# A change to a kernel

A Trainium2 kernel in Tile for eight cores. Each change is traced through the code before it is run; then its result is given, and at the end why.

## The inputs

From the reference program:

~~~python
kernel_name = 'mk_adj_resnorm_d2_adj_r2_6adcec'
_drawn_inputs = setup_float32
def setup_float32(seed: int=0):
    np.random.seed(seed)
    _w = jnp.asarray
    def _rec_inputs():
        import jax
        import jax.numpy as jnp
        _gk = jax.random.key(0)
        x = -0.0002928 + 1 * jax.random.normal(jax.random.fold_in(_gk, 1), (8192, 128), jnp.float32)
        _a = jax.random.bernoulli(jax.random.fold_in(_gk, 2), 0.000488281, (8192, 8192))
        _a = jnp.logical_or(_a, jnp.eye(8192, dtype=bool))
        _af = _a.astype(jnp.float32)
        _af = _af * jax.random.uniform(jax.random.fold_in(_gk, 3), (8192, 8192), jnp.float32, 0.05, 6.10351e-05)
        adj = _af
        return (x, adj)
    x, adj = _rec_inputs()
    def _L0_gnn_setup():
        import jax, jax.numpy as jnp
        import numpy as np
        N_NODES = 8192
        D_FEAT = 128
        key = jax.random.key(0)
        k1, k2, k3, k4 = jax.random.split(key, 4)
        X = jax.random.normal(k1, (N_NODES, D_FEAT), dtype=jnp.float32)
        A_hat = jax.random.uniform(k2, (N_NODES, N_NODES), dtype=jnp.float32) / N_NODES
        w = jax.random.uniform(k3, (N_NODES,), dtype=jnp.float32)
        W_agg = jax.random.normal(k4, (D_FEAT, D_FEAT), dtype=jnp.float32) / np.sqrt(D_FEAT)
        return {'X': X, 'A_hat': A_hat, 'w': w, 'W_agg': W_agg}
    _L0_gnn_all = _L0_gnn_setup()
    _L0_gnn_in = {k: v for k, v in _L0_gnn_all.items() if k in ('w', 'W_agg')}
    del _L0_gnn_all
    def _L1_gnn_setup():
        import jax, jax.numpy as jnp
        import numpy as np
        N = 8192
        F_IN = 128
        F_OUT = 128
        EPS = 0.0001
        key = jax.random.key(0)
        k1, k2, k3 = jax.random.split(key, 3)
        features = jax.random.normal(k1, (N, F_IN), dtype=jnp.float32)
        adj = jax.random.uniform(k2, (N, N), dtype=jnp.float32)
        limit = float(np.sqrt(6.0 / (F_IN + F_OUT)))
        weight = jax.random.uniform(k3, (F_IN, F_OUT), dtype=jnp.float32, minval=-limit, maxval=limit)
        return {'features': features, 'adj': adj, 'weight': weight}
    _L1_gnn_all = _L1_gnn_setup()
    _L1_gnn_in = {k: v for k, v in _L1_gnn_all.items() if k in ('weight',)}
    del _L1_gnn_all
    return {'x': x, 'adj': adj, 'L0_gnn_w': _L0_gnn_in['w'], 'L0_gnn_W_agg': _L0_gnn_in['W_agg'], 'L1_gnn_weight': _L1_gnn_in['weight']}
def setup_float32(seed=0):
    import zlib
    import numpy as np
    out = dict(_drawn_inputs(seed))
    spreads = {}
    factors = {}
    for name, (base, spread) in spreads.items():
        noise = np.random.default_rng([zlib.crc32(name.encode()), seed]).standard_normal(out[name].shape)
        drawn = base * np.exp(spread * noise) if base else spread * noise
        out[name] = jnp.asarray(drawn.astype(out[name].dtype))
    for name, factor in factors.items():
        out[name] = (out[name] * factor).astype(out[name].dtype)
    return out
def setup_inputs():
    return {k: jnp.asarray(v).astype(jnp.bfloat16) for k, v in setup_float32(0).items()}
~~~

## The kernel

This version passes the check below.

~~~python
from contextlib import ExitStack
import concourse.bass as bass
from concourse import mybir
from concourse.libnrt import PhysicalAddress, logical_to_physical_core_id
F32 = mybir.dt.float32
BF16 = mybir.dt.bfloat16
ACTF = mybir.ActivationFunctionType
ALU = mybir.AluOpType
ENG = mybir.EngineType
NB = 4
NK = 8
NR = 8
P = 128
NSTAGE = 7
def input_shard_spec():
    return {
        "adj": (("core_a", "core_b", "hbm"), None),
        "L0_gnn_w": (("core_a", "core_b", "hbm"),),
    }
class Plan:
    def __init__(self, ahead):
        self.tasks = {}
        self.ahead = ahead
    def add(self, name, eng, dur, deps=(), prio=0, lat=0.0, emit=None):
        self.tasks[name] = dict(eng=eng, dur=dur, deps=list(deps), prio=prio, lat=lat, emit=emit, n=len(self.tasks))
    def order(self):
        done, start, free = {}, {}, {}
        left = dict(self.tasks)
        while left:
            best = {}
            for name, t in left.items():
                if any(d not in done for d in t["deps"]):
                    continue
                ready = max([done[d] for d in t["deps"]], default=0.0)
                if t["eng"] == "dma" and t["prio"] and next(n for n in left if left[n]["eng"] == "dma" and left[n]["prio"]) != name:
                    continue
                best.setdefault(t["eng"], []).append((ready, name))
            pick = None
            for eng, c in best.items():
                f = free.get(eng, 0.0)
                s = max(f, min(r for r, _ in c))
                seen = s
                if eng in self.ahead:
                    urgent = [(left[n]["prio"], max(f, r)) for r, n in c if left[n]["prio"] <= 0 and r <= s + self.ahead[eng]]
                    if urgent:
                        seen = s = min(urgent)[1]
                    else:
                        seen = s + self.ahead[eng]
                name = min((n for r, n in c if r <= s), key=lambda n: (left[n]["prio"], left[n]["n"]))
                if pick is None or (seen, left[name]["n"]) < pick[:2]:
                    pick = (seen, left[name]["n"], name, s)
            name, s = pick[2:]
            t = left.pop(name)
            start[name] = s
            free[t["eng"]] = s + t["dur"]
            done[name] = s + t["dur"] + t["lat"]
        return sorted(start, key=lambda n: (start[n], self.tasks[n]["n"])), start
def kernel(tc, ins, outs):
    nc = tc.nc
    x, adj, wv, W0, W1 = (ins[k] for k in ("x", "adj", "L0_gnn_w", "L0_gnn_W_agg", "L1_gnn_weight"))
    out = outs[0]
    pid = nc.scalar.partition_id()
    x_k = x[:, :].rearrange("(r p e) d -> p r (e d)", r=NR, p=P, e=NK)
    w_k = wv[:].rearrange("(p e) -> p e", p=P, e=NK)
    a_k = adj[:, :].rearrange("(qq ii e) (r q c) -> e qq q ii r c", qq=4, ii=32, e=NK, r=NR, q=4, c=256)
    o_k = out[:, :].rearrange("(r p e) d -> p r e d", r=NR, p=P, e=NK)
    with ExitStack() as es:
        const = es.enter_context(tc.tile_pool(name="const", bufs=1))
        stage = es.enter_context(tc.tile_pool(name="stage", bufs=NSTAGE))
        work = es.enter_context(tc.tile_pool(name="work", bufs=2))
        ps0 = es.enter_context(tc.tile_pool(name="ps0", bufs=2, space=bass.MemoryType.PSUM))
        ps1 = es.enter_context(tc.tile_pool(name="ps1", bufs=1, space=bass.MemoryType.PSUM))
        psw = es.enter_context(tc.tile_pool(name="psw", bufs=2, space=bass.MemoryType.PSUM))
        Xs = const.tile([P, NR, NK, P], BF16, name="Xs")
        Xf = Xs[:].rearrange("p r e d -> p (r e d)")
        X1 = const.tile([P, NK, NR, P], BF16, name="X1")
        At = [const.tile([P, 32, 2, 4, 32], F32, name=f"At{b}") for b in range(NB)]
        w0 = const.tile([P, P], BF16, name="w0")
        w1 = const.tile([P, P], BF16, name="w1")
        w1l = const.tile([P, P], BF16, name="w1l")
        w1e = const.tile([P, P + 1], BF16, name="w1e")
        xo = const.tile([P, NK, P], BF16, name="xo")
        wl = const.tile([P, NK], BF16, name="wl")
        sg = const.tile([P, NK], F32, name="sg")
        sc = const.tile([P, NK], F32, name="sc")
        sel = const.tile([P, 1], F32, name="sel")
        eps = const.tile([P, 1], F32, name="eps")
        dmy = const.tile([P, 1], F32, name="dmy")
        wrm = const.tile([P, 4 * P], BF16, name="wrm")
        x1o = const.tile([P, NK, P], BF16, name="x1o")
        snd = [const.tile([P, P], BF16, name=f"snd{k}") for k in range(NK)]
        osd = [const.tile([P, 2, P], BF16, name=f"osd{b}") for b in range(NB)]
        acc1 = [ps1.tile([P, 2, P], F32, name=f"acc1_{k}") for k in range(NB)]
        nc.vector.memset(eps[:], 1e-5)
        nc.vector.memset(wrm[:], 0.0)
        for k in range(NK):
            nc.gpsimd.memset(snd[k][:, P - 1:P], 1.0)
        nc.gpsimd.iota(sel[:], pattern=[[0, 1]], base=-(P - 1), channel_multiplier=1, allow_small_or_imprecise_dtypes=True)
        nc.gpsimd.dma_start(out=wl[:], in_=w_k)
        nc.gpsimd.dma_start(out=w0[:], in_=W0[:, :])
        cc = es.enter_context(tc.collective(
            replica_groups=[list(range(8))], shared_outs=[X1[:], Xs[:]], sems=2 * NK + 3))
        es.enter_context(tc.manual_schedule(engines={ENG.PE, ENG.DVE, ENG.Activation}))
        def consts():
            nc.scalar.activation(sg[:], wl[:], ACTF.Sigmoid)
            nc.scalar.activation(dmy[:], eps[:], ACTF.Sqrt)
            nc.vector.tensor_scalar(sc[:], sg[:], -1.0, 2.0, op0=ALU.mult, op1=ALU.add)
        def late_consts():
            nc.gpsimd.dma_start(out=w1[:], in_=W1[:, :])
            nc.gpsimd.dma_start(out=w1l[:], in_=W1[P - 1:P, :].broadcast_to([P, P]))
            nc.gpsimd.tensor_sub(w1e[:, :P], w1[:], w1l[:])
            nc.gpsimd.tensor_scalar(w1e[:, P:], sel[:], 0.0, None, op0=ALU.is_equal)
        def moving(b):
            return At[b][:].rearrange("p t c a i -> p t (c a i)").bitcast(BF16).rearrange("p t (i two) -> p t i two", two=2)
        T = {}
        def half(me, j):
            r = 4 * (me % 2) + 2 * j
            return slice(r, r + 2)
        def load_x():
            for arm in tc.SwitchCoreId([ENG.SP]):
                for j in range(2):
                    rr = half(arm.logical % NR, j)
                    nc.sync.dma_start(out=Xs[:, rr].rearrange("p r e d -> p r (e d)"), in_=x_k[:, rr])
        def send_x():
            for arm in tc.SwitchCoreId([ENG.Pool]):
                me = arm.logical % NR
                phys = logical_to_physical_core_id(arm.logical - me + (me ^ 1), arm.node_id_4)
                pa = PhysicalAddress.from_phys(phys, node_id=arm.node_id_4)
                assert arm.pa.phys // 2 == phys // 2
                for j in range(2):
                    part = Xs[:, half(me, j)].rearrange("p r e d -> p (r e d)")
                    cc.remote_dma_fused([bass.RemoteDMATransfer(
                        srcs=[bass.Src(part)],
                        dsts=[bass.Dst(part, rid=pa.rid, pnc=pa.pnc, write_sem=cc.sems[2 * NK + 1 + j].sem)],
                        dma_engine_mask=0xffff)])
            for j in range(2):
                cc.wait_inc(cc.sems[2 * NK + 1 + j], 16, acquire=[Xs[:, 2 * j:2 * j + 2], Xs[:, 4 + 2 * j:6 + 2 * j]])
        def own_x(e0, e1):
            nc.scalar.copy(xo[:, e0:e1].rearrange("p e d -> p (e d)"),
                           Xs[:, bass.ds(pid, 1), e0:e1].rearrange("p r e d -> p (r e d)"))
        def load_a(k, qq):
            st = T["st", k, qq] = stage.tile([P, NR, 256], BF16, name="st")
            for q in range(4):
                nc.sync.dma_start(out=st[32 * q:32 * q + 32], in_=a_k[k, qq, q])
        def transpose(k, qq, h):
            nc.vector.transpose(
                At[k // 2][:, 16 * h:16 * h + 16, k % 2, qq].rearrange("p (r b) i -> p r b i", b=NB),
                T["st", k, qq][:, 4 * h:4 * h + 4].rearrange("p r c -> p (r c)").bitcast(F32).rearrange(
                    "p (r jj b) -> p r b jj", r=4, b=NB))
        def l0(k, h, rs):
            if ("acc", k) not in T:
                T["acc", k] = ps0.tile([P, 8, 64], F32, name="acc0")
            acc = T["acc", k]
            Ab = moving(k // 2)
            c0 = (k % 2) * P + 64 * h
            for r in rs:
                for e in range(NK):
                    nc.tensor.matmul(acc[:, h], Xs[:, r, e], Ab[:, r * 4 + e // 2, c0:c0 + 64, e % 2],
                                     start=(r == 0 and e == 0 and h == 0),
                                     stop=(r == NR - 1 and e == NK - 1), skip_group_check=True)
        def copy0(k):
            y = T["y", k] = work.tile([P, P], BF16, name="y0")
            nc.scalar.copy(y[:], T["acc", k][:, 0:2].rearrange("p h i -> p (h i)"))
        def mmz0(k):
            z = T["z", k] = psw.tile([P, 4 * P], F32, name="z")
            nc.tensor.matmul(z[:, :P], T["y", k][:], w0[:], start=True, stop=True)
        def relu0(k):
            t = T["t", k] = work.tile([P, P], F32, name="t0")
            nc.scalar.activation(t[:], T["z", k][:, :P], ACTF.Relu, scale=sg[:, k:k + 1])
        def stats(h, key, p0=0, p1=P):
            tag = str(key[0])
            st = work.tile([P, 6], F32, name=f"bs{tag}")
            mv = work.tile([P, 2], F32, name=f"mv{tag}")
            nc.vector.bn_stats(st[p0:p1], h[p0:p1])
            nc.vector.bn_aggr(mv[p0:p1], st[p0:p1])
            T[key] = [h, mv]
        def root(key, p0=0, p1=P):
            sd = work.tile([P, 1], F32, name=f"sd{key[0]}")
            nc.scalar.activation(sd[p0:p1], T[key][1][p0:p1, 1:2], ACTF.Sqrt, bias=eps[p0:p1])
            T[key].append(sd)
        def normal(dst, w, key, p0=0, p1=P):
            h, mv, sd = T[key]
            rs = work.tile([P, 1], F32, name=f"rs{key[0]}")
            nc.vector.reciprocal(rs[p0:p1], sd[p0:p1])
            nc.vector.tensor_scalar(dst, h[p0:p1, :w], mv[p0:p1, 0:1], rs[p0:p1], op0=ALU.subtract, op1=ALU.mult)
            T[key].append(rs)
        def ln0(k):
            h_ = work.tile([P, P], F32, name="h0")
            nc.vector.scalar_tensor_tensor(h_[:], xo[:, k], sc[:, k:k + 1], T["t", k][:], op0=ALU.mult, op1=ALU.add)
            stats(h_, (0, k))
        def exch(k):
            h_, mv, sd, rs = T[0, k]
            inc = cc.remote_dma_broadcast_einops(X1[:, k], snd[k][:], remote_sem=cc.sems[k], repeat="R p d -> S p R d")
            nc.gpsimd.tensor_scalar(x1o[:, k], h_[:], mv[:, 0:1], rs[:], op0=ALU.subtract, op1=ALU.mult)
            cc.wait_inc(cc.sems[k], inc, acquire=[X1[:, k]])
        A = lambda n, h: (n, acc1[n][:, h])
        pieces = [(i, 0, P, A(i % 4, i // 4)) for i in range(NK - 1)]
        pieces += [(NK - 1, 0, 64, A(3, 1)), (NK - 1, 64, P, A(1, 0))]
        NI = len(pieces)
        started = set()
        def l1(k, n, a):
            i, p0, p1, (bank, acc) = pieces[n]
            Ab = moving(i // 2)
            c0 = (i % 2) * P
            bank = (bank, n == NI - 1)
            for r in range(NR):
                nc.tensor.matmul(acc[:, a:a + 64], X1[:, k, r], Ab[:, r * 4 + k // 2, c0 + a:c0 + a + 64, k % 2],
                                 start=bank not in started, stop=k == NK - 1 and r == NR - 1, skip_group_check=True)
                started.add(bank)
        def copy1(n):
            i, p0, p1, (_, acc) = pieces[n]
            if ("y1", i) not in T:
                T["y1", i] = work.tile([P, P], BF16, name="y1")
                if p1 < P:
                    nc.scalar.copy(T["y1", i][:, p1:], wrm[:, p1:P])
            nc.scalar.copy(T["y1", i][:, p0:p1], acc[:, p0:p1])
        def mmz1(n):
            i = pieces[n][0]
            z = T["z1", n] = psw.tile([P, 4 * P], F32, name="z")
            nc.tensor.matmul(z[:, :P + 1], T["y1", i][:], w1e[:], start=True, stop=True)
        def recip1(n):
            _, p0, p1, _ = pieces[n]
            rr = T["rr", n] = work.tile([P, 1], F32, name="rr")
            nc.vector.reciprocal(rr[p0:p1], T["z1", n][p0:p1, P:P + 1])
        def relu1(n):
            _, p0, p1, _ = pieces[n]
            t = T["t1", n] = work.tile([P, P], F32, name="t1")
            nc.scalar.activation(t[p0:p1], T["z1", n][p0:p1, :P], ACTF.Relu, scale=T["rr", n][p0:p1])
        def ln1(n):
            i, p0, p1, _ = pieces[n]
            h_ = work.tile([P, P], F32, name="h1")
            nc.vector.scalar_tensor_tensor(h_[p0:p1], T["t1", n][p0:p1], 1e-4, x1o[p0:p1, i], op0=ALU.add, op1=ALU.add)
            stats(h_, (1, n), p0, p1)
        def store(n):
            i, p0, p1, _ = pieces[n]
            b, c = i // 2, i % 2
            if b < NB - 1:
                if c == 0:
                    return
                Ost = Xf[:, 2048 * b:2048 * b + 2048].rearrange("p (r c d) -> p r c d", r=NR, c=2)
                inc = cc.remote_dma_broadcast_einops(Ost, osd[b][:], remote_sem=cc.sems[NK + n], repeat="R p c d -> S p R c d")
                cc.wait_inc(cc.sems[NK + n], inc, acquire=[Ost])
                nc.sync.dma_start(out=o_k[:, :, 2 * b:2 * b + 2].rearrange("p r e d -> p r (e d)"),
                                  in_=Ost.rearrange("p r c d -> p r (c d)"))
                return
            Ost = Xf[:, 2048 * b:2048 * b + 2048].rearrange("p (r c d) -> p r c d", r=NR, c=2)
            mine = Ost[p0:p1, :, c]
            inc = cc.remote_dma_broadcast_einops(mine, osd[b][p0:p1, c], remote_sem=cc.sems[NK + n], repeat="R p d -> S p R d")
            cc.wait_inc(cc.sems[NK + n], inc, acquire=[mine])
            if c == 1:
                for a in range(p0, p1, 32):
                    nc.sync.dma_start(out=o_k[a:a + 32, :, 2 * b:2 * b + 2].rearrange("p r e d -> p r (e d)"),
                                      in_=Ost[a:a + 32].rearrange("p r c d -> p r (c d)"))
        def warm(n):
            for _ in range(n):
                nc.tensor.matmul(acc1[3][:].rearrange("p a i -> p (a i)"), wrm[:, :P], wrm[:, :2 * P], start=True, stop=True)
        load_x()
        send_x()
        warm(64)
        pl = Plan({"dve": 0.45, "pe": 0.05})
        halves = [(k, qq) for k in range(NK) for qq in range(4)]
        loads = [("A", n) for n in range(32)]
        small = {("A", 2): 0.04}
        pl.add("start", "dma", 1.15 + 3.2)
        for j in range(4):
            pl.add(("X", j), "p2p", 7.0 if j == 0 else 1.0 if j == 2 else 0.0)
        for ld in loads:
            deps = [("T", ld[1] - NSTAGE, 1)] if ld[0] == "A" and ld[1] >= NSTAGE else []
            for q in range(3):
                pl.add(ld + (q,), "dma", 0.397 + small.get(ld, 0), deps, prio=1)
            emit = lambda kq=halves[ld[1]]: load_a(*kq)
            pl.add(ld, "dma", 0.397 + small.get(ld, 0), deps, prio=1, lat=1.0)
            pl.add(("I",) + ld, "sp", 0.1, deps, emit=emit)
        pl.add("C", "dve", 0.1, [("X", 0)], emit=consts)
        for j, (e0, e1) in enumerate(((0, 1), (1, 4), (4, 8))):
            pl.add(("O", j), "act", 0.15 + 0.13 * (e1 - e0), [("X", g) for g in range(4)], prio=j, emit=lambda e0=e0, e1=e1: own_x(e0, e1))
        pl.add("W", "pool", 2.0, [("x", 1)], emit=late_consts)
        for n, (k, qq) in enumerate(halves):
            for h in range(2):
                pl.add(("T", n, h), "dve", 0.61, [("A", n)], prio=1, lat=0.12, emit=lambda k=k, qq=qq, h=h: transpose(k, qq, h))
        for k in range(NK):
            for h in range(2):
                for g in range(4):
                    td = [("T", 4 * k + 2 * h + a, c) for c in range(2) for a in range(2) if c <= g // 2 or k == 0]
                    if k == 0:
                        pl.add(("M", k, h, g), "pe", 0.53, td + [("X", g)], prio=1,
                               emit=lambda k=k, h=h, g=g: l0(k, h, [g, g + 4]))
                    elif g % 2:
                        pl.add(("M", k, h, g), "pe", 1.06, td, prio=1,
                               emit=lambda k=k, h=h, g=g: l0(k, h, range(2 * g - 2, 2 * g + 2)))
            md = [m for m in pl.tasks if m[0] == "M" and m[1] == k]
            pl.add(("c0", k), "act", 0.36, md, lat=0.18, emit=lambda k=k: copy0(k))
            pl.add(("z0", k), "pe", 0.07, [("c0", k)], lat=0.2, emit=lambda k=k: mmz0(k))
            pl.add(("r0", k), "act", 0.25, [("z0", k), "C"], lat=0.2, emit=lambda k=k: relu0(k))
            pl.add(("n0", k), "dve", 0.8, [("r0", k), ("O", 0 if k < 1 else 1 if k < 4 else 2)], lat=0.2, emit=lambda k=k: ln0(k))
            pl.add(("q0", k), "act", 0.19, [("n0", k)], lat=0.14, emit=lambda k=k: root((0, k)))
            pl.add(("e0", k), "dve", 0.46, [("q0", k)], lat=0.0, emit=lambda k=k: normal(snd[k][:, :P - 1], P - 1, (0, k)))
            pl.add(("x", k), "pool", 0.1, [("e0", k)], lat=1.4, emit=lambda k=k: exch(k))
            pl.add(("d", k), "dma", 0.73, [("x", k)], lat=0.55, prio=0)
            for n, (i, p0, p1, _) in enumerate(pieces):
                for a in range(p0, p1, 64):
                    pl.add(("L", k, n, a), "pe", 0.265, [("d", k)] + [("T", 4 * i + a // 32 + c, 1) for c in range(2)],
                           prio=2 + n + k / 100, emit=lambda k=k, n=n, a=a: l1(k, n, a))
        for n, (i, p0, p1, _) in enumerate(pieces):
            dst = osd[i // 2][p0:p1, i % 2]
            pl.add(("c1", n), "act", 0.36, [("L", k, n, a) for k in range(NK) for a in range(p0, p1, 64)], lat=0.18, emit=lambda n=n: copy1(n))
            pl.add(("z1", n), "pe", 0.07, [("c1", n)] + ([("b1", n - 2)] if n >= 2 else []), lat=0.1, emit=lambda n=n: mmz1(n))
            pl.add(("a1", n), "dve", 0.1, [("z1", n), "W"], lat=0.1, emit=lambda n=n: recip1(n))
            pl.add(("b1", n), "act", 0.25, [("a1", n)], lat=0.2, emit=lambda n=n: relu1(n))
            pl.add(("n1", n), "dve", 0.75, [("b1", n)], lat=0.2, emit=lambda n=n: ln1(n))
            pl.add(("q1", n), "act", 0.19, [("n1", n)], lat=0.14, emit=lambda n=n, p0=p0, p1=p1: root((1, n), p0, p1))
            pl.add(("e1", n), "dve", 0.46, [("q1", n)], lat=0.0,
                   emit=lambda n=n, p0=p0, p1=p1, dst=dst: normal(dst, P, (1, n), p0, p1))
            pl.add(("s", n), "pool", 0.5, [("e1", n)], lat=2.0, emit=lambda n=n: store(n))
        for t in ("c1", "z1", "a1", "b1", "n1", "q1", "e1"):
            pl.tasks[t, NI - 1]["prio"] = -1
        seq, start = pl.order()
        pe_free = None
        for name in seq:
            t = pl.tasks[name]
            if t["eng"] == "pe":
                if pe_free is not None and start[name] - pe_free > 1.0:
                    warm(int((start[name] - pe_free - 0.3) / 0.131))
                pe_free = start[name] + t["dur"]
            if pl.tasks[name]["emit"]:
                pl.tasks[name]["emit"]()
~~~

## The check

Each version is built for the chip and then run in the instruction-level simulator with its race detector on. The run must end, and the outputs must be finite and agree with the reference within bounds. A version can fail by a data race, a semaphore race, a deadlock, NaN or inf, wrong values, a read of memory that it has not written, or a refusal by the build. The simulator fills memory that was never written with NaN and refuses most reads of bytes that still belong to an earlier tile. Tile gives a tile its slot at its first write; tiles of one tag take their slots in the order in which the code first writes them, while other ready work may be reordered; a deadlock over slots is found when the kernel is built. The race detector takes semaphore waits and drains, with what follows from them, as order. Queue order serves between TensorE's matmuls and transposes, except in the row-tile case below; on another engine it does not order a compute instruction's write after an earlier compute instruction's read, whatever the distance. It also counts as data races, when nothing orders them, two engines on one PSUM bank and 32-partition quadrant, reads included; two matmuls from different row tiles of one tiling mode into one bank and quadrant; and two Pool instructions in which different Q7 cores both read or both write the same 16 partitions, the cores being counted from each operand's start partition. A wait on an engine's compute instruction covers its earlier compute instructions. Most reads of SBUF or PSUM bytes last written under another tensor's name are refused, padding included.

## Change 1, to the kernel above

~~~diff
--- before.py
+++ after.py
@@ -132,7 +132,7 @@
                     cc.remote_dma_fused([bass.RemoteDMATransfer(
                         srcs=[bass.Src(part)],
                         dsts=[bass.Dst(part, rid=pa.rid, pnc=pa.pnc, write_sem=cc.sems[2 * NK + 1 + j].sem)],
-                        dma_engine_mask=0xffff)])
+                        dma_engine_mask=0xff << 8 * j)])
             for j in range(2):
                 cc.wait_inc(cc.sems[2 * NK + 1 + j], 16, acquire=[Xs[:, 2 * j:2 * j + 2], Xs[:, 4 + 2 * j:6 + 2 * j]])
         def own_x(e0, e1):
~~~

### Trace

1. The diff has one hunk, inside `send_x`. `dma_engine_mask=0xffff` becomes `dma_engine_mask=0xff << 8 * j`. It touches the two remote transfers of `Xs` halves per core and the semaphores `cc.sems[17]` and `cc.sems[18]` (2*NK + 1 + j with NK = 8). No tile, tag, PSUM bank, shape or access pattern is altered.

2. Values of the mask. In Python `*` binds tighter than `<<`, so the expression is `0xff << (8*j)`. Trip j=0 gives 0x00ff, engines 0 to 7; trip j=1 gives 0xff00, engines 8 to 15. Both fit in 16 bits and do not overlap. Before, each transfer named all 16 engines; now each names 8.

3. Do the bytes still all move? For me=0, `half(0, 0)` is slice(0, 2) and `half(0, 1)` is slice(2, 4); for me=1 they are 4:6 and 6:8. Each part is 128 partitions by 2*8*128 = 2048 bf16, 4096 bytes per partition. Over 8 engines that is 16 partitions each, an even split, so neither division nor coverage is disturbed. The mask chooses carriers, not addresses.

4. Does the send still follow the load? `load_x` writes `Xs[:, rr]` on SP, and the source is that same slice. The dependency goes by tile access, which the mask does not enter. Each core writes its own halves into its peer's same-named slices, so core 0 fills 0:4 on core 1 and core 1 fills 4:8 on core 0. Local loads and remote arrivals stay on disjoint rows, which closes a write-write race.

5. Can the two transfers meet one another's wait? j=0 raises sem 17, j=1 raises sem 18, and each semaphore has one sender, the peer `me ^ 1`. Thus no different increments can meet one wait, and a semaphore race is not opened.

6. How high does each semaphore climb? The wait is `cc.wait_inc(cc.sems[2 * NK + 1 + j], 16, ...)`, with a literal 16, and the value returned by `remote_dma_fused` is discarded. The Trainium skill (DMA: Bandwidth & Descriptors) explains that the semaphore counts engines: every participating engine's last descriptor adds one after its data. With mask 0xffff that gives 16 from one transfer, which matches the literal.

7. With 8 bits set, is the missing 8 made up elsewhere? The same page says that on HWDGE the issuing sequencer writes the remaining 16 − k, and that on ordinary SWDGE all 16 engines post. Here the increment lands on a peer's `write_sem`, sent from Pool, and the explicit mask restricts the engines. The page does not say that a masked remote transfer is topped up. The printed lines of the other remote path, `inc = cc.remote_dma_broadcast_einops(...)` followed by `cc.wait_inc(cc.sems[k], inc, ...)`, show an amount taken from the call, which suggests that a remote increment depends on how the engines are shared out. The builder's deciding line is left out; a per-engine weight of 2 would also give 16.

8. Consequence under plain counting. On every core sem 17 goes 0 to 8 and stops; nothing else in `send_x` raises it. The first `wait_inc` asks for 16 on the Pool side. The acquire covers `Xs[:, 0:2]` and `Xs[:, 4:6]`, so `own_x` and the first `l0` matmuls, which read those rows, are held. Later Pool work, `late_consts` and `exch`, stands behind it too. All eight cores stop alike, with sem 18 also stuck at 8.

9. If instead 16 is always delivered, is there an early pass? Then each of the 8 engines would add its share after its own data, so a full 16 would still mean that all data landed. No stale read follows, and the values are unchanged. In that case the change only divides the engines between the halves.

10. Weighing. Addresses, ordering and semaphore ownership close. The riskiest point is the literal 16 against a halved engine set. One increment per engine leaves 8 on each semaphore, certain on every schedule, and the forecast is a hang at the `Xs` wait. The remaining doubt is a normalised increment, under which the version would pass.

Verdict before the run: it deadlocks (chance of passing: 36 in 100).

### Result

The version deadlocked.

~~~text
concourse.bass_interp.DeadlockException: Deadlock detected!
 Core 1 deadlocked waiting for Sem142 (Activation_88), sem=1 is_ge 7 in instruction I-2574
 Core 1 deadlocked waiting for Sem121 (DVE_88), sem=16 is_ge 20 in instruction I-2586
~~~

## Trying a fix

Step 8 found this: 8 reached against an announced 16. Core 1's Sem142 (Activation_88), 1 of 7, and Sem121 (DVE_88), 16 of 20, are likely downstream waits; neither is an `Xs` semaphore. The announcement must match each eight-engine mask.

~~~diff
--- before.py
+++ after.py
@@ -135,5 +135,5 @@
                         dma_engine_mask=0xff << 8 * j)])
             for j in range(2):
-                cc.wait_inc(cc.sems[2 * NK + 1 + j], 16, acquire=[Xs[:, 2 * j:2 * j + 2], Xs[:, 4 + 2 * j:6 + 2 * j]])
+                cc.wait_inc(cc.sems[2 * NK + 1 + j], 8, acquire=[Xs[:, 2 * j:2 * j + 2], Xs[:, 4 + 2 * j:6 + 2 * j]])
         def own_x(e0, e1):
             nc.scalar.copy(xo[:, e0:e1].rearrange("p e d -> p (e d)"),
~~~

Each peer transfer has eight masked engines, so a count of 8 is both reachable and complete; readers of either `Xs` half are released only after its data. Each semaphore keeps one sender, and addresses are unchanged. The risk is the engine weight: if the masked transfer adds another total, 8 could be early or the wait could remain short. The deadlock and the count for the full mask speak for one per engine. Chance of passing: 86 in 100.

The patched version passed the check.

The run confirms that 8 meets each masked transfer and that no further fault was hidden (the patched version was not run on a chip). It cures the mismatch: in the simulator 8 is the whole count of each transfer, not an early threshold. Both eight-engine masks stay, no order is added and nothing of the change is given up. The one edited line serves both semaphores, and no other printed line names a mask.

## Why change 1 failed

The transfers must be able to reach the count declared for their semaphore, and reaching it must mean that the data has landed. An increment left out of the count is safe only where it is ordered after the wait or after the counted increments. The rule comes from the code and the pair of runs. In the passing kernel each peer transfer named 16 engines, which met the literal 16 in `wait_inc`.

Whether a chip would hang is unclear: the Trainium skill's page on DMA bandwidth and descriptors has each participating engine add one, but describes top-ups to 16 for HWDGE and a full 16 for SWDGE. If a chip brought the masked transfer to 16, the unpatched version would not hang there, and the patched count of 8 could be met before all data had landed.

The trace in hindsight. Steps 6 to 8 decided it. Step 8 is false in "The first `wait_inc` asks for 16 on the Pool side": it executes nothing there, and later accesses to the acquired `Xs` rows wait. Its "Later Pool work, `late_consts` and `exch`, stands behind it too" is false for the same reason: `late_consts` touches no `Xs`, and `exch` is held only through the data it needs. "All eight cores stop alike" is not shown; the message names core 1.

Step 7 rested on a left-out line and offered "a per-engine weight of 2 would also give 16". The deadlock at 16 together with the pass of the patched version at 8 settles that doubt, and with it step 9's case of 16 always delivered, for the simulator.

To carry over. When a change alters the engine mask of a remote transfer, recount what it adds to its semaphore and compare that with any literal count in the matching `wait_inc`, then find which readers of the acquired buffer wait on it.
